# A change to a kernel

A Trainium2 kernel in Tile for eight cores. Each change is traced through the code before it is run; then its result is given, and at the end why.

## The inputs

From the reference program:

~~~python
kernel_name = 'mk_prb_d1_jaxref_r8_ab6775'
_drawn_inputs = setup_float32
def setup_float32(seed: int=0):
    np.random.seed(seed)
    _w = jnp.asarray
    def _L0_attn_setup():
        import jax, jax.numpy as jnp
        import numpy as np
        NUM_HEADS = 16
        PAD_ID = 0.0
        key = jax.random.key(0)
        ks = jax.random.split(key, 9)
        B, T, C = (2, 256, 128)
        x = jax.random.normal(ks[0], (B, T, C), dtype=jnp.float32)
        lim = (6.0 / (C + C)) ** 0.5
        def w(k):
            return jax.random.uniform(k, (C, C), dtype=jnp.float32, minval=-lim, maxval=lim)
        def b(k):
            return jax.random.uniform(k, (C,), dtype=jnp.float32)
        return {'x': x, 'wq_w': w(ks[1]), 'wq_b': b(ks[2]), 'wk_w': w(ks[3]), 'wk_b': b(ks[4]), 'wv_w': w(ks[5]), 'wv_b': b(ks[6]), 'wo_w': w(ks[7]), 'wo_b': b(ks[8])}
    _L0_attn_in = _L0_attn_setup()
    def _L0_ffn_setup():
        import jax, jax.numpy as jnp
        import numpy as np
        N_EXP = 8
        TOP_K = 2
        CAPACITY_FACTOR = 1.25
        key = jax.random.key(0)
        ks = jax.random.split(key, 5)
        B, T, D = (4, 128, 128)
        H = 4 * D
        E = N_EXP
        x = jax.random.normal(ks[0], (B, T, D), jnp.float32)
        gate_w = jax.random.normal(ks[1], (D, E), jnp.float32) * 0.02
        c_fc = jax.random.normal(ks[2], (E, D, H), jnp.float32) * 0.02
        fc_bias = jnp.zeros((E, 1, H), jnp.float32)
        c_proj = jax.random.normal(ks[3], (E, H, D), jnp.float32) * 0.02
        proj_bias = jnp.zeros((E, 1, D), jnp.float32)
        return dict(x=x, gate_w=gate_w, c_fc=c_fc, fc_bias=fc_bias, c_proj=c_proj, proj_bias=proj_bias)
    _L0_ffn_in = _L0_ffn_setup()
    _d = {'L0_attn_x': _L0_attn_in['x'], 'L0_attn_wq_w': _L0_attn_in['wq_w'], 'L0_attn_wq_b': _L0_attn_in['wq_b'], 'L0_attn_wk_w': _L0_attn_in['wk_w'], 'L0_attn_wk_b': _L0_attn_in['wk_b'], 'L0_attn_wv_w': _L0_attn_in['wv_w'], 'L0_attn_wv_b': _L0_attn_in['wv_b'], 'L0_attn_wo_w': _L0_attn_in['wo_w'], 'L0_attn_wo_b': _L0_attn_in['wo_b'], 'L0_ffn_gate_w': _L0_ffn_in['gate_w'], 'L0_ffn_c_fc': _L0_ffn_in['c_fc'], 'L0_ffn_fc_bias': _L0_ffn_in['fc_bias'], 'L0_ffn_c_proj': _L0_ffn_in['c_proj'], 'L0_ffn_proj_bias': _L0_ffn_in['proj_bias']}
    _x0 = _d['L0_attn_x']
    _d['L0_attn_x'] = jax.random.normal(jax.random.fold_in(jax.random.key(0), 1), (8, 512, 128), dtype=_x0.dtype)
    del _x0
    return _d
def setup_float32(seed=0):
    import zlib
    import numpy as np
    out = dict(_drawn_inputs(seed))
    spreads = {'L0_ffn_fc_bias': (0.0, 0.625), 'L0_ffn_proj_bias': (0.0, 0.1)}
    factors = {'L0_attn_wk_b': 8.0}
    for name, (base, spread) in spreads.items():
        noise = np.random.default_rng([zlib.crc32(name.encode()), seed]).standard_normal(out[name].shape)
        drawn = base * np.exp(spread * noise) if base else spread * noise
        out[name] = jnp.asarray(drawn.astype(out[name].dtype))
    for name, factor in factors.items():
        out[name] = (out[name] * factor).astype(out[name].dtype)
    return out
def setup_inputs():
    return {k: jnp.asarray(v).astype(jnp.bfloat16) for k, v in setup_float32(0).items()}
~~~

## The kernel

This version passes the check below.

~~~python
from contextlib import ExitStack
import numpy as np
import concourse.bass as bass
import concourse.tile as tile
from concourse import mybir
from concourse.libnrt import (
    PhysicalAddress,
    get_dma_mask_from_physical,
    logical_to_physical_core_id,
)
F32 = mybir.dt.float32
BF = mybir.dt.bfloat16
U32 = mybir.dt.uint32
F16 = mybir.dt.float16
ALU = mybir.AluOpType
ACTF = mybir.ActivationFunctionType
AX = mybir.AxisListType
ET = mybir.EngineType
GROUPS = [list(range(8))]
ALL = ("core_a", "core_b", "hbm")
C0 = 192
HC = C0 // 2
NS = 8 * C0
def input_shard_spec():
    return {"L0_attn_x": (ALL, None, None)}
def b3(ap, shape, pat, **kw):
    return ap.rearrange(pat, **kw).to_broadcast(shape)
def kernel(tc, ins, outs):
    nc = tc.nc
    x = ins["L0_attn_x"]
    out = outs[0]
    CAP = 1280.0
    SCALE = 8 ** -0.5
    LIM = (80.0 / SCALE) ** 2 / 128
    V_ = nc.vector
    G_ = nc.gpsimd
    A_ = nc.scalar
    T_ = nc.tensor
    lt = np.zeros((8, 8), np.float32)
    for p in range(8):
        lt[p, :p] = 1.0
    lt_dram = nc.inline_tensor(lt, name="lt_tab")
    yd = nc.dram_tensor("yd", [NS, 128], BF)
    with (
        tc.sbuf_pool(name="const", bufs=1) as cp,
        tc.sbuf_pool(name="work", bufs=1) as wp,
        tc.sbuf_pool(name="pp", bufs=5) as pp,
        tc.psum_pool(name="psS", bufs=2) as psS,
        tc.psum_pool(name="psV", bufs=1) as psV,
        tc.psum_pool(name="psM", bufs=1) as psM,
        tc.psum_pool(name="psG", bufs=2) as psG,
        tc.manual_schedule(),
        ExitStack() as stack,
    ):
        Y = wp.tile([HC, 16, 128], BF, name="Y")
        Yg = wp.tile([128, 2, 4, 128], BF, name="Yg")
        xgT = wp.tile([128, NS], BF, name="xgT")
        fin = [wp.tile([128, 256], BF, name=f"fin{h}") for h in range(2)]
        acc = wp.tile([128, 4, 128], F32, name="acc")
        NG = 13
        units = [("x", n) for n in range(NG)] + [("g", e) for e in range(8)] + [("x", n) for n in range(NG, 32)]
        live = {}
        hs = {}
        pvs = {}
        def pre_unit(u):
            if u >= len(units):
                return
            kind, n = units[u]
            S = psS.tile([128, 4, 256], F32, name="S", tag="S")
            live[u] = [S, None]
            if kind == "x":
                j, g, kt = n // 8, n % 8 // 4, n % 4
                for i in range(2):
                    if j < 2:
                        q_ = QM[:, :, 128 * j:128 * (j + 1)]
                    else:
                        q_ = QM[:, :, 256:512].rearrange("c i (b p) -> c i b p", p=128)[:, :, :, 64 * (j - 2):64 * (j - 1)]
                    T_.matmul(S[:, 2 * i:2 * i + 2, :].rearrange("p a b -> p (a b)"),
                              lhsT=KM[2 * g + i][:, 128 * kt:128 * (kt + 1)], rhs=q_, start=True, stop=True)
            else:
                for t in range(4):
                    T_.matmul(S[:, t, 0:C0], lhsT=W1[:, n, t:512:4], rhs=xgT[:, C0 * n:C0 * (n + 1)],
                              start=True, stop=True)
        def act_unit(u):
            kind, n = units[u]
            S = live[u][0]
            if kind == "x":
                P = pp.tile([128, 8, 128], BF, name="P", tag="P")
                A_.activation(P[:].rearrange("p h q -> p (h q)"), S[:].rearrange("p a b -> p (a b)"), ACTF.Exp,
                              scale=SCALE if n else sc0[:])
            else:
                P = pp.tile([128, 4, C0], BF, name="H", tag="H")
                A_.activation(P[:], S[:, :, 0:C0], ACTF.Gelu)
            live[u][1] = P
        def post_unit(u):
            kind, n = units[u]
            P = live.pop(u)[1]
            if kind == "x":
                j, g, kt = n // 8, n % 8 // 4, n % 4
                if n % 8 == 0:
                    pvs[j] = psV.tile([128, 16, 9], F32, name="pv", tag="pv")
                for i in range(8):
                    h = 8 * g + i
                    T_.matmul(pvs[j][:, h, :], lhsT=P[:, i, :], rhs=V[:, kt, h, :],
                              start=(n % 8 == 0 and i == 0), stop=(kt == 3), skip_group_check=True)
            else:
                hs[n] = P
        def y_half(q):
            n, hf = q // 2, q % 2
            if q % 4 == 0:
                pvs["y"] = psG.tile([HC, 4, 128], F32, name="y", tag="g")
            y = pvs["y"]
            for t in range(4):
                T_.matmul(y[:, q % 4, :], lhsT=hs[n][:, t, HC * hf:HC * (hf + 1)], rhs=W2[:, n, t, :],
                          start=(t == 0), stop=(t == 3))
            if q % 4 == 3:
                e2 = n // 2
                V_.tensor_tensor(Y[:, 4 * e2:4 * e2 + 4, :].rearrange("p (e f) d -> p e f d", f=2),
                                 y[:].rearrange("p (e f) d -> p e f d", f=2),
                                 b3(pb[0:HC, 2 * e2:2 * e2 + 2, :], [HC, 2, 2, 128], "p e (o d) -> p e o d", o=1), op=ALU.add)
                nc.sync.dma_start(out=yd[4 * HC * e2:4 * HC * (e2 + 1), :].rearrange("(c p) d -> p c d", p=HC),
                                  in_=Y[:, 4 * e2:4 * e2 + 4, :])
        ot = {}
        def fin1(j, half=2):
            pv = pvs[j]
            if half != 1:
                ot[j] = wp.tile([128, 16, 8], BF, name=f"o{j}")
            sl = [slice(0, 8), slice(8, 16), slice(0, 16)][half]
            n = sl.stop - sl.start
            rec = wp.tile([128, 16], F32, name=f"rec{j}{half}")
            V_.reciprocal(rec[:, sl], pv[:, sl, 8])
            V_.tensor_tensor(ot[j][:, sl, :], pv[:, sl, 0:8], b3(rec[:, sl], [128, n, 8], "p (h o) -> p h o", o=1), op=ALU.mult)
        def fin2(j):
            pso = psM.tile([128, 128], BF, name="pso", tag="m")
            T_.transpose(pso[:], ot[j][:].rearrange("p h d -> p (h d)"), ident[:])
            oT = wp.tile([128, 128], BF, name=f"oT{j}")
            V_.tensor_scalar(oT[:], pso[:], colsT[:, 1:2], None, op0=ALU.add)
            ot[j] = oT
        def fin3(j):
            psa = psM.tile([128, 256], F32, name="psa", tag="m")
            if j < 2:
                T_.matmul(psa[:, 0:128], lhsT=ot[j][:], rhs=WT[:, 3, :], start=True, stop=True)
                V_.scalar_tensor_tensor(acc[:, j, :], psa[:, 0:128], good[:], acc[:, j, :], op0=ALU.mult, op1=ALU.add)
            else:
                sl = slice(64 * (j - 2), 64 * (j - 1))
                for b in range(2):
                    T_.matmul(psa[sl, 128 * b:128 * (b + 1)], lhsT=ot[j][:, 64 * b:64 * (b + 1)], rhs=WT[:, 3, :],
                              start=True, stop=True)
                V_.scalar_tensor_tensor(fin[1][sl, :], psa[sl, :], good[sl, :], acc[sl, 2:4, :].rearrange("p j d -> p (j d)"),
                                        op0=ALU.mult, op1=ALU.add)
        eps = cp.tile([128, 1], F32, name="eps")
        V_.memset(eps[:], 1e-5)
        ones = cp.tile([128, 128], BF, name="ones")
        V_.memset(ones[:], 1.0)
        eps4 = cp.tile([128, 4], F32, name="eps4")
        V_.memset(eps4[:], 1e-5)
        mhalf = cp.tile([128, 4], F32, name="mhalf")
        V_.memset(mhalf[:], -0.5)
        scr = cp.tile([128, 1], F32, name="scr")
        A_.activation(scr[:], eps[:], ACTF.Exp)
        KM = [wp.tile([128, 512], BF, name=f"KM{r}") for r in range(4)]
        QM = wp.tile([128, 4, 512], BF, name="QM")
        V_.memset(KM[0][:], 0.0)
        V_.memset(KM[1][:], 0.0)
        outbuf = [cp.tile([128, 8, 256], BF, name=f"outbuf{h}") for h in range(2)]
        V_.memset(outbuf[0][:], 0.0)
        onesf = cp.tile([128, 128], F32, name="onesf")
        V_.memset(onesf[:], 1.0)
        good = cp.tile([128, 1], F32, name="good")
        V_.memset(good[:], 1.0)
        ident = cp.tile([128, 128], BF, name="ident")
        G_.memset(ident[:], 0.0)
        G_.affine_select(out=ident[:], in_=ident[:], compare_op=ALU.not_equal, fill=1.0, base=0,
                         pattern=[[-1, 128]], channel_multiplier=1)
        hm = cp.tile([128, 16], F32, name="hm")
        G_.memset(hm[:], 1.0)
        G_.affine_select(out=hm[:], in_=hm[:], compare_op=ALU.is_ge, fill=0.0, base=0,
                         pattern=[[-8, 16]], channel_multiplier=1)
        G_.affine_select(out=hm[:], in_=hm[:], compare_op=ALU.is_ge, fill=0.0, base=7,
                         pattern=[[8, 16]], channel_multiplier=-1)
        hm4 = cp.tile([128, 4], F32, name="hm4")
        V_.tensor_reduce(hm4[:], hm[:].rearrange("p (r i) -> p i r", i=4), axis=AX.X, op=ALU.add)
        hx = cp.tile([128, 4, 128], BF, name="hx")
        G_.tensor_copy(hx[:], b3(hm4[:], [128, 4, 128], "p (h o) -> p h o", o=1))
        X = cp.tile([128, 4, 128], BF, name="X")
        nc.sync.dma_start(out=X[:], in_=x[:, :, :].rearrange("a (p j) c -> p (a j) c", j=4))
        W4 = [cp.tile([128, 128], BF, name=f"W4{i}") for i in range(4)]
        colb = cp.tile([128, 2], BF, name="colb")
        gw = cp.tile([128, 8], BF, name="gw")
        nc.sync.dma_start(out=W4[0][:], in_=ins["L0_attn_wq_w"][:, :])
        nc.sync.dma_start(out=W4[1][:], in_=ins["L0_attn_wk_w"][:, :])
        nc.sync.dma_start(out=colb[:, 0:1], in_=ins["L0_attn_wq_b"][:].rearrange("(c o) -> c o", o=1))
        nc.sync.dma_start(out=W4[2][:], in_=ins["L0_attn_wv_w"][:, :])
        nc.sync.dma_start(out=gw[:], in_=ins["L0_ffn_gate_w"][:, :])
        nc.sync.dma_start(out=W4[3][:], in_=ins["L0_attn_wo_w"][:, :])
        nc.sync.dma_start(out=colb[:, 1:2], in_=ins["L0_attn_wv_b"][:].rearrange("(c o) -> c o", o=1))
        W1 = cp.tile([128, 8, 512], BF, name="W1")
        W1b = cp.tile([128, 8, 512], BF, name="W1b")
        nc.sync.dma_start(out=W1[127:128, :, :], in_=ins["L0_ffn_fc_bias"][:, :, :].rearrange("e o h -> o e h"))
        for h in range(2):
            sl = slice(4 * h, 4 * h + 4)
            nc.sync.dma_start(out=W1[0:127, sl, :], in_=ins["L0_ffn_c_fc"][sl, 0:127, :].rearrange("e d h -> d e h"))
            nc.sync.dma_start(out=W1b[0:127, sl, :],
                              in_=ins["L0_ffn_c_fc"][sl, 127:128, :].rearrange("e o h -> o e h").broadcast_to([127, 4, 512]))
        px = psS.tile([128, 2, 512], F32, name="px", tag="S")
        pst = psV.tile([128, 4, 128], BF, name="pst", tag="pv")
        pK = psG.tile([128, 512], F32, name="pK", tag="g")
        psw = psG.tile([128, 4, 128], BF, name="psw", tag="g")
        pA = psM.tile([128, 128], F32, name="pA", tag="m")
        st = wp.tile([128, 4, 6], F32, name="st")
        mv = wp.tile([128, 4, 2], F32, name="mv")
        rstd = wp.tile([128, 4], F32, name="rstd")
        ve = wp.tile([128, 4], F32, name="ve")
        xn = wp.tile([128, 4, 128], BF, name="xn")
        xT = wp.tile([128, 512], BF, name="xT")
        xnT = wp.tile([128, 512], BF, name="xnT")
        qT = wp.tile([128, 512], BF, name="qT")
        colsT = cp.tile([128, 2], F32, name="colsT")
        WT = cp.tile([128, 4, 128], BF, name="WT")
        S48 = [128, 4, 8]
        S248 = [128, 2, 4, 8]
        pre = wp.tile(S248, F32, name="pre")
        rsum = wp.tile([128, 16], F32, name="rsum")
        hmR = wp.tile([128, 16], BF, name="hmR")
        sq = wp.tile([128, 512], BF, name="sq")
        junk = wp.tile([128, 64], F32, name="junk")
        viol = wp.tile([128, 2], F32, name="viol")
        sc0 = wp.tile([128, 1], F32, name="sc0")
        ok0 = wp.tile([128, 1], F32, name="ok0")
        hm4s = wp.tile([128, 4], F32, name="hm4s")
        psg = px[:, 1, 0:40].rearrange("p (j e) -> p j e", e=8)
        def rpow(a, b):
            G_.tensor_tensor(ve[:, a:b], mv[:, a:b, 1], eps4[:, a:b], op=ALU.add)
            G_.tensor_tensor(rstd[:, a:b], ve[:, a:b], mhalf[:, a:b], op=ALU.pow)
        def warmup(n, o=pK):
            for _ in range(n):
                T_.matmul(o[:, 0:128], lhsT=ones[:], rhs=ones[:], start=True, stop=True)
        def qmask(i, a, b):
            V_.tensor_scalar(QM[:, i, a:b], qT[:, a:b], hm4s[:, i:i + 1], None, op0=ALU.mult)
        def kmask(r):
            G_.tensor_copy(KM[r][32 * r:32 * r + 32, :], kb[32 * r:32 * r + 32, :])
        def norm(j, eng=V_):
            eng.tensor_scalar(xn[:, j, :], X[:, j, :], mv[:, j, 0:1], rstd[:, j:j + 1],
                              op0=ALU.subtract, op1=ALU.mult)
            if j < 3:
                T_.transpose(pst[:, j, :], xn[:, j, :], ident[:])
        warmup(17)
        for j in range(4):
            T_.matmul(px[:, 0, 128 * j:128 * (j + 1)], lhsT=X[:, j, :], rhs=ident[:], start=True, stop=True)
        for i in range(2):
            T_.transpose(psw[:, i, :], W4[i][:], ident[:])
        warmup(8)
        V_.bn_stats(st[:, 0, :], X[:, 0, :])
        V_.bn_aggr(mv[:, 0, :], st[:, 0, :])
        rpow(0, 1)
        A_.copy(WT[:, 0:2, :], psw[:, 0:2, :])
        for j in range(1, 4):
            V_.bn_stats(st[:, j, :], X[:, j, :])
        for j in range(1, 4):
            V_.bn_aggr(mv[:, j, :], st[:, j, :])
        rpow(1, 4)
        T_.matmul(px[:, 1, 128:256], lhsT=WT[:, 1, :], rhs=WT[:, 1, :], start=True, stop=True)
        norm(0)
        T_.transpose(psw[:, 2, :], W4[2][:], ident[:])
        warmup(2)
        V_.tensor_copy(colsT[:, 0:1], colb[:, 0:1])
        V_.tensor_reduce(rsum[:], px[:, 1, 128:256].rearrange("p (h d) -> p h d", d=8), axis=AX.X, op=ALU.add,
                         apply_absolute_value=True)
        V_.tensor_copy(xnT[:, 0:128], pst[:, 0, :])
        T_.matmul(pK[:, 0:128], lhsT=WT[:, 1, :], rhs=xnT[:, 0:128], start=True, stop=True)
        T_.matmul(pA[:], lhsT=WT[:, 0, :], rhs=xnT[:, 0:128], start=True, stop=True)
        A_.copy(xT[:], px[:, 0, :])
        for j in range(4):
            T_.matmul(psg[:, j, :], lhsT=xT[:, 128 * j:128 * (j + 1)], rhs=gw[:], start=True, stop=True)
        T_.matmul(psg[:, 4, :], lhsT=ones[:], rhs=gw[:], start=True, stop=True)
        for r in range(2):
            A_.copy(KM[r][32 * r:32 * r + 32, 0:128], pK[32 * r:32 * r + 32, 0:128])
        A_.copy(WT[:, 2, :], psw[:, 2, :])
        V_.memset(pre[:, :, 0, :], 0.0)
        V_.tensor_tensor(hmR[:], rsum[:], hm[:], op=ALU.mult)
        norm(1)
        V_.tensor_scalar(qT[:, 0:128], pA[:], colsT[:, 0:1], None, op0=ALU.add)
        A_.activation(sq[:, 0:128], qT[:, 0:128], ACTF.Square)
        lgs = wp.tile([128, 5, 8], F32, name="lgs")
        A_.copy(lgs[:], psg[:])
        norm(2)
        norm(3, G_)
        T_.transpose(pst[:, 3, :], xn[:, 3, :], ident[:])
        V_.tensor_tensor(QM[:, :, 0:128], b3(qT[:, 0:128], [128, 4, 128], "p (o q) -> p o q", o=1), hx[:], op=ALU.mult)
        T_.matmul(px[:, 1, 64:80], lhsT=sq[:, 0:128], rhs=hmR[:], start=True, stop=True)
        V_.tensor_scalar(junk[:, 0:16], px[:, 1, 64:80], LIM, 0.0, op0=ALU.is_gt, op1=ALU.add, accum_out=viol[:, 0:1])
        pre_unit(0)
        T_.matmul(px[:, 1, 80:81], lhsT=onesf[:], rhs=viol[:, 0:1], start=True, stop=True)
        km = wp.tile([128, 4], F32, name="km")
        V = wp.tile([128, 4, 16, 9], BF, name="V")
        V_.tensor_copy(xnT[:, 128:512], pst[:, 1:4, :].rearrange("p a b -> p (a b)"))
        T_.matmul(pK[:, 128:512], lhsT=WT[:, 1, :], rhs=xnT[:, 128:512], start=True, stop=True)
        V_.tensor_tensor(km[:], X[:, :, 0], mv[:, :, 0], op=ALU.not_equal)
        V_.tensor_scalar(sc0[:], px[:, 1, 80:81], 0.5, SCALE, op0=ALU.is_lt, op1=ALU.mult)
        V_.tensor_scalar(ok0[:], px[:, 1, 80:81], 0.5, None, op0=ALU.is_lt)
        for r in range(2):
            V_.tensor_scalar(KM[r][32 * r:32 * r + 32, 128:256], pK[32 * r:32 * r + 32, 128:256],
                             ok0[32 * r:32 * r + 32, :], None, op0=ALU.mult)
        V_.tensor_copy(V[:, :, :, 8], b3(km[:], [128, 4, 16], "p (j o) -> p j o", o=1))
        warmup(5, pA)
        pre_unit(1)
        T_.transpose(psw[:, 3, :], W4[3][:], ident[:])
        kb = wp.tile([128, 512], BF, name="kb")
        V_.tensor_scalar(kb[:], pK[:], ok0[:], None, op0=ALU.mult)
        for r in range(2):
            V_.tensor_copy(KM[r][32 * r:32 * r + 32, 256:512], kb[32 * r:32 * r + 32, 256:512])
        V_.tensor_copy(WT[:, 3, :], psw[:, 3, :])
        lg = wp.tile(S48, F32, name="lg")
        V_.scalar_tensor_tensor(lg[:], mv[:, :, 0:1].to_broadcast(S48), -1.0, lgs[:, 4:5, :].to_broadcast(S48),
                                op0=ALU.mult, op1=ALU.mult)
        psv = psM.tile([128, 4, 128], F32, name="psv", tag="m")
        for j in range(4):
            T_.matmul(psv[:, j, :], lhsT=xnT[:, 128 * j:128 * (j + 1)], rhs=WT[:, 2, :], start=True, stop=True)
        def vcols():
            V_.tensor_scalar(V[:, 0, :, 0:8], psv[:, 0, :].rearrange("p (h d) -> p h d", d=8),
                             km[:, 0:1], None, op0=ALU.mult)
            V_.tensor_tensor(V[:, 1:4, :, 0:8], psv[:, 1:4, :].rearrange("p j (h d) -> p j h d", d=8),
                             b3(km[:, 1:4], [128, 3, 16, 8], "p (j h d) -> p j h d", h=1, d=1), op=ALU.mult)
        def route_q():
            psq = psG.tile([128, 384], F32, name="psq", tag="g")
            T_.matmul(psq[:], lhsT=WT[:, 0, :], rhs=xnT[:, 128:512], start=True, stop=True)
            V_.tensor_scalar(qT[:, 128:512], psq[:], colsT[:, 0:1], None, op0=ALU.add)
        upper = cp.tile([128, 128], BF, name="upper")
        G_.affine_select(out=upper[:], in_=ones[:], compare_op=ALU.is_gt, fill=0.0, base=0,
                         pattern=[[1, 128]], channel_multiplier=-1)
        iota8 = cp.tile([128, 8], F32, name="iota8")
        G_.iota(iota8[:], pattern=[[1, 8]], base=0, channel_multiplier=0, allow_small_or_imprecise_dtypes=True)
        rowno = cp.tile([128, C0], F16, name="rowno")
        G_.iota(rowno[:], pattern=[[1, C0]], base=1, channel_multiplier=0, allow_small_or_imprecise_dtypes=True)
        bo = cp.tile([128, 128], BF, name="bo")
        nc.sync.dma_start(out=bo[:], in_=ins["L0_attn_wo_b"][:].rearrange("(o c) -> o c", o=1).broadcast_to([128, 128]))
        W2 = cp.tile([128, 8, 4, 128], BF, name="W2")
        nc.sync.dma_start(out=W2[:], in_=ins["L0_ffn_c_proj"][:, :, :].rearrange("e (p t) d -> p e t d", t=4))
        pb = cp.tile([128, 8, 128], BF, name="pb")
        nc.sync.dma_start(out=pb[:], in_=ins["L0_ffn_proj_bias"][:, :, :].rearrange("e o d -> o e d").broadcast_to([128, 8, 128]))
        pid = nc.sync.partition_id()
        ltm = cp.tile([128, 8], F32, name="ltm")
        nc.sync.dma_start(out=ltm[:], in_=lt_dram[bass.ds(pid, 1), :].broadcast_to([128, 8]))
        m8 = wp.tile([128, 4, 8], F32, name="m8")
        i8 = wp.tile([128, 4, 8], U32, name="i8")
        i8f = wp.tile([128, 2, 4], F32, name="i8f")
        oh = wp.tile(S248, F32, name="oh")
        tot = wp.tile([128, 2, 8], BF, name="tot")
        lower = wp.tile([128, 2, 8], F32, name="lower")
        mine = wp.tile([1, 18], F32, name="mine")
        V_.memset(mine[:, 17:18], 0.0)
        slot = wp.tile([128, 2, 4], F32, name="slot")
        vk = wp.tile([128, 2, 4], F32, name="vk")
        gidx = wp.tile([128, 2, 4], U32, name="gidx")
        xs = wp.tile([128, 4, 128], BF, name="xs")
        G = wp.tile([128, 4, NS], BF, name="G")
        ohs = wp.tile(S48, F32, name="ohs")
        rsel = wp.tile(S48, F32, name="rsel")
        keep = wp.tile(S248, F32, name="keep")
        over = wp.tile([1, 8, 9], F32, name="over")
        nbad = wp.tile([1, 1], F32, name="nbad")
        bad = wp.tile([1, 1], U32, name="bad")
        every = wp.tile([1, 8, 18], F32, name="every")
        dl = wp.tile([128, 4], F32, name="dl")
        ed = wp.tile([128, 4], F32, name="ed")
        wk = wp.tile([128, 2, 4], F32, name="wk")
        wf = wp.tile([128, 2, 4], F32, name="wf")
        for r in (2, 3):
            G_.memset(KM[r][:], 0.0)
        def w1_bias(t):
            sl = slice(2 * t, 2 * t + 2)
            G_.tensor_tensor(W1[0:127, sl, :], W1[0:127, sl, :], W1b[0:127, sl, :], op=ALU.subtract)
        G_.tensor_copy(xs[:], xn[:])
        G_.memset(xs[:, :, 127:128], 1.0)
        kmask(2)
        kmask(3)
        w1_bias(0)
        w1_bias(1)
        G_.memset(outbuf[1][:], 0.0)
        w1_bias(2)
        w1_bias(3)
        def route_a():
            vcols()
            V_.tensor_tensor(lg[:], lg[:], lgs[:, 0:4, :], op=ALU.add)
            for j in range(4):
                V_.max(m8[:, j, :], lg[:, j, :])
            V_.tensor_tensor(dl[:], m8[:, :, 1], m8[:, :, 0], op=ALU.subtract)
            for j in range(4):
                V_.max_index(i8[:, j, :], m8[:, j, :], lg[:, j, :])
            V_.tensor_tensor(dl[:], dl[:], rstd[:], op=ALU.mult)
        def route_a2():
            V_.tensor_copy(i8f[:].rearrange("p k j -> p j k"), i8[:, :, 0:2])
            V_.tensor_tensor(sq[:, 128:320], qT[:, 128:320], qT[:, 128:320], op=ALU.mult)
            V_.tensor_tensor(oh[:], b3(iota8[:], S248, "p (a b e) -> p a b e", a=1, b=1),
                             b3(i8f[:], S248, "p k (j o) -> p k j o", o=1), op=ALU.is_equal)
            V_.tensor_tensor(sq[:, 320:512], qT[:, 320:512], qT[:, 320:512], op=ALU.mult)
            V_.tensor_copy(pre[:, :, 1, :], oh[:, :, 0, :])
            V_.tensor_tensor(pre[:, :, 2, :], oh[:, :, 0, :], oh[:, :, 1, :], op=ALU.add)
            V_.tensor_tensor(ohs[:], oh[:, 0], oh[:, 1], op=ALU.add)
            V_.tensor_tensor(pre[:, :, 3, :], pre[:, :, 2, :], oh[:, :, 2, :], op=ALU.add)
            V_.tensor_copy(colsT[:, 1:2], colb[:, 1:2])
            V_.tensor_tensor(tot[:], pre[:, :, 3, :], oh[:, :, 3, :], op=ALU.add)
        def route_b():
            psc = psM.tile([128, 2, 16], F32, name="psc", tag="m")
            pz = psG.tile([128, 64], F32, name="pz", tag="g")
            pvs["pz"] = pz
            for j in range(3):
                T_.matmul(pz[:, 16 * j:16 * (j + 1)], lhsT=sq[:, 128 * (j + 1):128 * (j + 2)], rhs=hmR[:], start=True, stop=True)
            T_.matmul(psc[:, 0, :], lhsT=upper[:], rhs=tot[:].rearrange("p k e -> p (k e)"), start=True, stop=True)
            T_.matmul(psc[:, 1, :], lhsT=ones[:], rhs=tot[:].rearrange("p k e -> p (k e)"), start=True, stop=True)
            V_.tensor_scalar(junk[:, 16:64], pz[:, 0:48], LIM, viol[:, 0:1], op0=ALU.is_gt, op1=ALU.add, accum_out=viol[:, 1:2])
            V_.tensor_copy(lower[:], psc[:, 0, :].rearrange("p (k e) -> p k e", k=2))
            V_.tensor_copy(mine[:].rearrange("p (k e) -> p k e", k=2)[:, :, 0:8], psc[0:1, 1, :].rearrange("p (k e) -> p k e", k=2))
            V_.tensor_tensor(pre[:], pre[:], b3(lower[:], S248, "p k (o e) -> p k o e", o=1), op=ALU.add)
            a48 = wp.tile(S48, F32, name="a48")
            V_.tensor_tensor(a48[:], pre[:, 0], pre[:, 1], op=ALU.add)
            V_.scalar_tensor_tensor(rsel[:], a48[:], 1.0, ohs[:], op0=ALU.add, op1=ALU.mult)
        def route_b2():
            pz = pvs["pz"]
            T_.matmul(pz[:, 48:49], lhsT=onesf[:], rhs=viol[:, 1:2], start=True, stop=True)
            V_.tensor_scalar(hm4s[:], pz[:, 48:49].to_broadcast([128, 4]), 0.5, None, op0=ALU.is_lt)
            V_.tensor_scalar(mine[:, 8:9], pz[0:1, 48:49], 1000.0, None, op0=ALU.mult)
            V_.tensor_tensor(hm4s[:], hm4s[:], hm4[:], op=ALU.mult)
            for i in range(4):
                qmask(i, 128, 256)
            hot(0, (0,))
        def route_c():
            tmp2 = wp.tile(S248, F32, name="tmp2")
            V_.tensor_tensor(tmp2[:], oh[:], b3(rsel[:], S248, "p (o j) e -> p o j e", o=1), op=ALU.mult)
            V_.tensor_reduce(vk[:], tmp2[:], axis=AX.X, op=ALU.add)
            V_.scalar_tensor_tensor(slot[:], i8f[:], float(C0), vk[:], op0=ALU.mult, op1=ALU.add)
            V_.tensor_scalar(vk[:], vk[:], float(C0), None, op0=ALU.is_le)
            V_.scalar_tensor_tensor(gidx[:], slot[:], 1.0, vk[:], op0=ALU.subtract, op1=ALU.mult)
        def hot(t, js=range(4)):
            for j in js:
                for e in (2 * t, 2 * t + 1):
                    V_.tensor_scalar(G[:, j, C0 * e:C0 * (e + 1)], rowno[:], rsel[:, j, e:e + 1], None, op0=ALU.is_equal)
        def moe_in(t, js):
            n = 2 * C0
            for j in js:
                if j == 0:
                    pvs["xg"] = psG.tile([128, n], F32, name=f"psxg{t}", tag="g")
                T_.matmul(pvs["xg"][:], lhsT=xs[:, j, :], rhs=G[:, j, n * t:n * (t + 1)], start=(j == 0), stop=(j == 3))
                if j == 3:
                    V_.tensor_copy(xgT[:, n * t:n * (t + 1)], pvs["xg"][:])
        def exchange(cc):
            inc = cc.remote_dma_broadcast_einops(every[:], mine[:], remote_sem=cc.sems[3], repeat="R p f -> S p R f")
            cc.wait_inc(cc.sems[3], inc, acquire=[every[:]])
            G_.tensor_tensor(acc[:], X[:], b3(bo[:], [128, 4, 128], "p (o c) -> p o c", o=1), op=ALU.add)
        def weights_a():
            A_.activation(ed[:], dl[:], ACTF.Exp)
        def weights_b():
            V_.tensor_scalar(wk[:, 1, :], ed[:], 1.0, None, op0=ALU.add)
            V_.reciprocal(wk[:, 0, :], wk[:, 1, :])
            V_.tensor_tensor(wk[:, 1, :], wk[:, 0, :], ed[:], op=ALU.mult)
            pse = psM.tile([128, 8, 18], F32, name="pse", tag="m")
            T_.matmul(pse[:].rearrange("p r e -> p (r e)"), lhsT=onesf[0:1, :], rhs=every[:].rearrange("p r e -> p (r e)"),
                      start=True, stop=True)
            cnt = wp.tile([128, 8, 18], F32, name="cnt")
            V_.tensor_tensor(cnt[:], pse[:], b3(ltm[:], [128, 8, 18], "p (r o) -> p r o", o=1), op=ALU.mult)
            base9 = wp.tile([128, 2, 9], F32, name="base")
            base = base9[:, :, 0:8]
            V_.tensor_reduce(base9[:].rearrange("p k e -> p (k e)"), cnt[:].rearrange("p r e -> p e r"), axis=AX.X, op=ALU.add)
            tot1 = wp.tile([128, 8], F32, name="tot1")
            V_.tensor_reduce(tot1[:], pse[:, :, 0:8].rearrange("p r e -> p e r"), axis=AX.X, op=ALU.add)
            V_.tensor_tensor(base9[:, 1, 0:8], base9[:, 1, 0:8], tot1[:], op=ALU.add)
            V_.tensor_tensor(keep[:], pre[:], b3(base, S248, "p k (o e) -> p k o e", o=1), op=ALU.add)
            V_.tensor_scalar(keep[:], keep[:], CAP, None, op0=ALU.is_lt)
            V_.tensor_tensor(keep[:], keep[:], oh[:], op=ALU.mult)
            V_.tensor_reduce(wf[:], keep[:], axis=AX.X, op=ALU.add)
            V_.tensor_tensor(wf[:], wf[:], wk[:], op=ALU.mult)
            V_.scalar_tensor_tensor(wf[:], wf[:], good[:], vk[:], op0=ALU.mult, op1=ALU.mult)
        def check():
            V_.tensor_tensor(over[:], every[:, :, 0:9], every[:, :, 9:18], op=ALU.add)
            V_.tensor_scalar(over[:], over[:], C0 + 0.5, 0.0, op0=ALU.is_gt, op1=ALU.add, accum_out=nbad[:])
            V_.tensor_scalar(bad[:], nbad[:], 0.5, None, op0=ALU.is_gt)
        def fallback():
            flag = nc.values_load(bad[0:1, 0:1], min_val=0, max_val=1)
            with tc.If(flag == 1, preferred_fallthrough_block=False):
                weights_b()
                wt = wp.tile(S48, F32, name="wt")
                for k in range(2):
                    V_.tensor_tensor(keep[:, k], keep[:, k], b3(wk[:, k, :], S48, "p (j o) -> p j o", o=1), op=ALU.mult)
                V_.tensor_tensor(wt[:], keep[:, 0], keep[:, 1], op=ALU.add)
                V_.memset(good[:], 0.0)
                V_.tensor_tensor(acc[:], X[:], b3(bo[:], [128, 4, 128], "p (o c) -> p o c", o=1), op=ALU.add)
                pen = wp.tile([128, 4], F32, name="pen")
                V_.tensor_scalar(pen[:], km[:], 1.0, 1e30, op0=ALU.subtract, op1=ALU.mult)
                D = wp.tile([128, 4, 128], BF, name="D")
                for j in range(4):
                    V_.tensor_scalar(D[:, j, :], ident[:], pen[:, j:j + 1], None, op0=ALU.mult)
                pT = psG.tile([128, 4, 128], BF, name="pT", tag="g")
                for j in range(4):
                    T_.transpose(pT[:, j, :], xs[:, j, :], ident[:])
                xsT = wp.tile([128, 512], BF, name="xsT")
                V_.tensor_copy(xsT[:], pT[:].rearrange("p j t -> p (j t)"))
                KS = wp.tile([128, 4, 512], BF, name="KS")
                QS = wp.tile([128, 4, 512], BF, name="QS")
                O = wp.tile([128, 4, 4, 4, 8], BF, name="OS")
                V5 = V[:].rearrange("p t (r i) d -> p t r i d", i=4)
                pk = psG.tile([128, 512], F32, name="pk", tag="g")
                T_.matmul(pk[:], lhsT=WT[:, 1, :], rhs=xnT[:], start=True, stop=True)
                pq = psG.tile([128, 512], F32, name="pq", tag="g")
                T_.matmul(pq[:], lhsT=WT[:, 0, :], rhs=xnT[:], start=True, stop=True)
                qb = wp.tile([128, 512], BF, name="qb")
                V_.tensor_scalar(qb[:], pq[:], colsT[:, 0:1], None, op0=ALU.add)
                V_.memset(KS[:], 0.0)
                for r in range(4):
                    V_.tensor_copy(KS[32 * r:32 * r + 32, r, :], pk[32 * r:32 * r + 32, :])
                    V_.tensor_scalar(QS[:, r, :], qb[:], hm4[:, r:r + 1], None, op0=ALU.mult)
                with tc.For_i(0, 4, 1) as r, tc.For_i(0, 4, 1) as j:
                    for i in range(4):
                        S = psG.tile([128, 512], F32, name="Sg", tag="g")
                        T_.matmul(S[:], lhsT=QS[:, i, bass.ds(j * 128, 128)], rhs=KS[:, bass.ds(r, 1), :].rearrange("p o k -> p (o k)"),
                                  start=True, stop=False)
                        T_.matmul(S[:], lhsT=ones[:], rhs=D[:].rearrange("p j t -> p (j t)"), start=False, stop=True)
                        m = wp.tile([128, 2], F32, name="ms")
                        den = wp.tile([128, 1], F32, name="dens")
                        V_.tensor_reduce(m[:, 0:1], S[:], axis=AX.X, op=ALU.max)
                        V_.tensor_scalar(m[:, 1:2], m[:, 0:1], -SCALE, None, op0=ALU.mult)
                        P = wp.tile([128, 512], BF, name="Ps")
                        A_.activation(P[:], S[:], ACTF.Exp, bias=m[:, 1:2], scale=SCALE, accum_out=den[:])
                        pP = psG.tile([128, 4, 128], BF, name="pP", tag="g")
                        for kt in range(4):
                            T_.transpose(pP[:, kt, :], P[:, 128 * kt:128 * (kt + 1)], ident[:])
                        PT = wp.tile([128, 4, 128], BF, name="PTs")
                        V_.tensor_copy(PT[:], pP[:])
                        po = psM.tile([128, 8], F32, name="po", tag="m")
                        for kt in range(4):
                            T_.matmul(po[:], lhsT=PT[:, kt, :], rhs=V5[:, kt, bass.ds(r, 1), i, 0:8].rearrange("p o d -> p (o d)"),
                                      start=(kt == 0), stop=(kt == 3))
                        V_.reciprocal(den[:], den[:])
                        V_.tensor_scalar(O[:, bass.ds(j, 1), bass.ds(r, 1), i, :].rearrange("p a b d -> p (a b d)"),
                                         po[:], den[:], None, op0=ALU.mult)
                for j in range(4):
                    pso = psM.tile([128, 128], BF, name="pso", tag="m")
                    T_.transpose(pso[:], O[:, j].rearrange("p r i d -> p (r i d)"), ident[:])
                    oT = wp.tile([128, 128], BF, name="oTs")
                    V_.tensor_scalar(oT[:], pso[:], colsT[:, 1:2], None, op0=ALU.add)
                    psa = psM.tile([128, 128], F32, name="psa", tag="m")
                    T_.matmul(psa[:], lhsT=oT[:], rhs=WT[:, 3, :], start=True, stop=True)
                    V_.tensor_tensor(acc[:, j, :], acc[:, j, :], psa[:], op=ALU.add)
                with tc.For_i(0, 8, 1) as e:
                    H = wp.tile([128, 4, 512], BF, name="Hs")
                    for t in range(4):
                        S = psG.tile([128, 512], F32, name="Sg", tag="g")
                        T_.matmul(S[:], lhsT=W1[:, bass.ds(e, 1), t:512:4].rearrange("p o h -> p (o h)"), rhs=xsT[:],
                                  start=True, stop=True)
                        A_.activation(H[:, t, :], S[:], ACTF.Gelu)
                    for j in range(4):
                        py = psG.tile([128, 128], F32, name="py", tag="g")
                        for t in range(4):
                            T_.matmul(py[:], lhsT=H[:, t, 128 * j:128 * (j + 1)],
                                      rhs=W2[:, bass.ds(e, 1), t, :].rearrange("p o d -> p (o d)"), start=(t == 0), stop=(t == 3))
                        yt = wp.tile([128, 128], F32, name="yt")
                        V_.tensor_tensor(yt[:], py[:], pb[:, bass.ds(e, 1), :].rearrange("p o d -> p (o d)"), op=ALU.add)
                        V_.scalar_tensor_tensor(acc[:, j, :], yt[:], wt[:, j, bass.ds(e, 1)], acc[:, j, :], op0=ALU.mult, op1=ALU.add)
        def gather():
            for j in range(4):
                for k in range(2):
                    G_.indirect_dma_start(Yg[:, k, j, :], None, yd[:, :],
                                          bass.IndirectOffsetOnAxis(gidx[:, k, j:j + 1], 0))
        def combine(j, last):
            V_.scalar_tensor_tensor(acc[:, j, :], Yg[:, 0, j, :], wf[:, 0, j:j + 1], acc[:, j, :], op0=ALU.mult, op1=ALU.add)
            o_ = fin[j // 2][:, 128 * (j % 2):128 * (j % 2 + 1)] if last else acc[:, j, :]
            V_.scalar_tensor_tensor(o_, Yg[:, 1, j, :], wf[:, 1, j:j + 1], acc[:, j, :], op0=ALU.mult, op1=ALU.add)
        def ship(h):
            b = min(h, 1)
            sl = [slice(0, 128), slice(0, 64), slice(64, 128)][h]
            for arm in tc.SwitchCoreId([ET.Pool], n=256):
                r = arm.logical % 8
                src = logical_to_physical_core_id(arm.logical, arm.node_id_4, trn_type="TRN2")
                dst = logical_to_physical_core_id(arm.logical - r, arm.node_id_4, trn_type="TRN2")
                pa = PhysicalAddress.from_phys(dst)
                cc.remote_dma(outbuf[b][sl, r, :], fin[b][sl, :], remote_sem=cc.sems[h], pid=pa.pnc,
                              routing_id=arm.pa.rid, dma_engine_mask=get_dma_mask_from_physical(src, dst))
                if r == 0:
                    n = 0
                    for rr in range(8):
                        s2 = logical_to_physical_core_id(arm.logical + rr, arm.node_id_4, trn_type="TRN2")
                        n += bin(get_dma_mask_from_physical(s2, dst)).count("1")
                    cc.wait_inc(cc.sems[h], n, acquire=[outbuf[b][sl, :, :]])
            ov = out[:, :, :].rearrange("r (p q) c -> p r (q c)", p=128)
            nc.sync.dma_start(out=ov[sl, :, 256 * b:256 * (b + 1)], in_=outbuf[b][sl, :, :])
        route_a()
        cc = stack.enter_context(tc.collective(replica_groups=GROUPS, sems=4,
                                               shared_outs=[every[:], outbuf[0][:], outbuf[1][:]]))
        xu = {n: u for u, (k, n) in enumerate(units) if k == "x"}
        gu = {n: u for u, (k, n) in enumerate(units) if k == "g"}
        hooks = {}
        def at(u, f, *a):
            hooks.setdefault(u, []).append((f, a))
        at(0, route_q)
        at(0, route_a2)
        at(3, route_b)
        at(4, route_b2)
        at(4, exchange, cc)
        at(4, hot, 0, (1, 2, 3))
        at(6, hot, 1, (0, 1))
        at(7, fin1, 0)
        at(7, moe_in, 0, (0,))
        at(8, hot, 1, (2, 3))
        at(8, moe_in, 0, (1,))
        at(9, moe_in, 0, (2, 3))
        at(9, hot, 2)
        at(10, moe_in, 1, (0, 1))
        at(11, moe_in, 1, (2, 3))
        at(11, hot, 3, (0, 1))
        at(12, moe_in, 2, range(4))
        at(12, hot, 3, (2, 3))
        at(14, moe_in, 3, (0, 1))
        at(15, moe_in, 3, (2, 3))
        at(15, lambda: [qmask(i, 256, 512) for i in range(4)])
        at(13, fin2, 0)
        at(14, fin3, 0)
        at(6, weights_a)
        at(gu[2], route_c)
        at(xu[15], fin1, 1)
        at(xu[15] + 2, fin2, 1)
        at(xu[15] + 3, fin3, 1)
        at(xu[23], fin1, 2)
        at(xu[23] + 2, fin2, 2)
        at(xu[15] + 4, weights_b)
        at(gu[5], check)
        last = len(units) - 1
        at(last - 5, combine, 0, True)
        at(last - 4, combine, 1, True)
        at(last - 4, ship, 0)
        at(last - 3, fin1, 3, 0)
        at(last - 3, combine, 2, False)
        at(last - 2, combine, 3, False)
        at(last - 2, fin3, 2)
        at(last - 1, ship, 1)
        q = 0
        for u, n in enumerate((0, 0, 1, 1, 2, 2, 2, 4, 2, 1, 1)):
            for _ in range(n):
                at(gu[0] + u, y_half, q)
                q += 1
        at(gu[7] + 3, gather)
        at(gu[7], fallback)
        for u in range(len(units)):
            act_unit(u)
            pre_unit(u + 2)
            post_unit(u)
            for f, a_ in hooks.get(u, []):
                f(*a_)
        fin1(3, 1)
        fin2(3)
        fin3(3)
        ship(2)
~~~

## The check

Each version is built for the chip and then run in the instruction-level simulator with its race detector on. The run must end, and the outputs must be finite and agree with the reference within bounds. A version can fail by a data race, a semaphore race, a deadlock, NaN or inf, wrong values, a read of memory that it has not written, or a refusal by the build. The simulator fills memory that was never written with NaN and refuses most reads of bytes that still belong to an earlier tile. Tile gives a tile its slot at its first write; tiles of one tag take their slots in the order in which the code first writes them, while other ready work may be reordered; a deadlock over slots is found when the kernel is built.

## Change 1, to the kernel above

~~~diff
--- before.py
+++ after.py
@@ -45,6 +45,7 @@
         tc.sbuf_pool(name="const", bufs=1) as cp,
         tc.sbuf_pool(name="work", bufs=1) as wp,
         tc.sbuf_pool(name="pp", bufs=5) as pp,
+        tc.sbuf_pool(name="hp", bufs=8) as hp,
         tc.psum_pool(name="psS", bufs=2) as psS,
         tc.psum_pool(name="psV", bufs=1) as psV,
         tc.psum_pool(name="psM", bufs=1) as psM,
@@ -89,7 +90,7 @@
                 A_.activation(P[:].rearrange("p h q -> p (h q)"), S[:].rearrange("p a b -> p (a b)"), ACTF.Exp,
                               scale=SCALE if n else sc0[:])
             else:
-                P = pp.tile([128, 4, C0], BF, name="H", tag="H")
+                P = hp.tile([128, 4, C0], BF, name="H", tag="H")
                 A_.activation(P[:], S[:, :, 0:C0], ACTF.Gelu)
             live[u][1] = P
         def post_unit(u):
@@ -237,8 +238,8 @@
                 T_.matmul(o[:, 0:128], lhsT=ones[:], rhs=ones[:], start=True, stop=True)
         def qmask(i, a, b):
             V_.tensor_scalar(QM[:, i, a:b], qT[:, a:b], hm4s[:, i:i + 1], None, op0=ALU.mult)
-        def kmask(r):
-            G_.tensor_copy(KM[r][32 * r:32 * r + 32, :], kb[32 * r:32 * r + 32, :])
+        def kmask(r, a, b):
+            G_.tensor_copy(KM[r][32 * r:32 * r + 32, a:b], kb[32 * r:32 * r + 32, a:b])
         def norm(j, eng=V_):
             eng.tensor_scalar(xn[:, j, :], X[:, j, :], mv[:, j, 0:1], rstd[:, j:j + 1],
                               op0=ALU.subtract, op1=ALU.mult)
@@ -298,27 +299,26 @@
         V_.tensor_tensor(km[:], X[:, :, 0], mv[:, :, 0], op=ALU.not_equal)
         V_.tensor_scalar(sc0[:], px[:, 1, 80:81], 0.5, SCALE, op0=ALU.is_lt, op1=ALU.mult)
         V_.tensor_scalar(ok0[:], px[:, 1, 80:81], 0.5, None, op0=ALU.is_lt)
-        for r in range(2):
-            V_.tensor_scalar(KM[r][32 * r:32 * r + 32, 128:256], pK[32 * r:32 * r + 32, 128:256],
-                             ok0[32 * r:32 * r + 32, :], None, op0=ALU.mult)
-        V_.tensor_copy(V[:, :, :, 8], b3(km[:], [128, 4, 16], "p (j o) -> p j o", o=1))
+        def kearly(c):
+            sl = slice(128 * c, 128 * c + 128)
+            for r in range(2):
+                V_.tensor_scalar(KM[r][32 * r:32 * r + 32, sl], pK[32 * r:32 * r + 32, sl], ok0[32 * r:32 * r + 32, :],
+                                 None, op0=ALU.mult)
+        kearly(1)
         warmup(5, pA)
         pre_unit(1)
         T_.transpose(psw[:, 3, :], W4[3][:], ident[:])
-        kb = wp.tile([128, 512], BF, name="kb")
-        V_.tensor_scalar(kb[:], pK[:], ok0[:], None, op0=ALU.mult)
-        for r in range(2):
-            V_.tensor_copy(KM[r][32 * r:32 * r + 32, 256:512], kb[32 * r:32 * r + 32, 256:512])
-        V_.tensor_copy(WT[:, 3, :], psw[:, 3, :])
-        lg = wp.tile(S48, F32, name="lg")
-        V_.scalar_tensor_tensor(lg[:], mv[:, :, 0:1].to_broadcast(S48), -1.0, lgs[:, 4:5, :].to_broadcast(S48),
-                                op0=ALU.mult, op1=ALU.mult)
+        kearly(2)
         psv = psM.tile([128, 4, 128], F32, name="psv", tag="m")
         for j in range(4):
             T_.matmul(psv[:, j, :], lhsT=xnT[:, 128 * j:128 * (j + 1)], rhs=WT[:, 2, :], start=True, stop=True)
+        V_.tensor_scalar(V[:, 0, :, 0:8], psv[:, 0, :].rearrange("p (h d) -> p h d", d=8),
+                         km[:, 0:1], None, op0=ALU.mult)
+        V_.tensor_copy(V[:, :, :, 8], b3(km[:], [128, 4, 16], "p (j o) -> p j o", o=1))
+        kearly(3)
+        kb = wp.tile([128, 512], BF, name="kb")
+        V_.tensor_scalar(kb[:], pK[:], ok0[:], None, op0=ALU.mult)
         def vcols():
-            V_.tensor_scalar(V[:, 0, :, 0:8], psv[:, 0, :].rearrange("p (h d) -> p h d", d=8),
-                             km[:, 0:1], None, op0=ALU.mult)
             V_.tensor_tensor(V[:, 1:4, :, 0:8], psv[:, 1:4, :].rearrange("p j (h d) -> p j h d", d=8),
                              b3(km[:, 1:4], [128, 3, 16, 8], "p (j h d) -> p j h d", h=1, d=1), op=ALU.mult)
         def route_q():
@@ -341,6 +341,7 @@
         pid = nc.sync.partition_id()
         ltm = cp.tile([128, 8], F32, name="ltm")
         nc.sync.dma_start(out=ltm[:], in_=lt_dram[bass.ds(pid, 1), :].broadcast_to([128, 8]))
+        lg = wp.tile(S48, F32, name="lg")
         m8 = wp.tile([128, 4, 8], F32, name="m8")
         i8 = wp.tile([128, 4, 8], U32, name="i8")
         i8f = wp.tile([128, 2, 4], F32, name="i8f")
@@ -372,15 +373,17 @@
             G_.tensor_tensor(W1[0:127, sl, :], W1[0:127, sl, :], W1b[0:127, sl, :], op=ALU.subtract)
         G_.tensor_copy(xs[:], xn[:])
         G_.memset(xs[:, :, 127:128], 1.0)
-        kmask(2)
-        kmask(3)
+        for a, b in ((0, 128), (128, 512)):
+            for r in (2, 3):
+                kmask(r, a, b)
         w1_bias(0)
         w1_bias(1)
-        G_.memset(outbuf[1][:], 0.0)
         w1_bias(2)
-        w1_bias(3)
         def route_a():
             vcols()
+            V_.tensor_copy(WT[:, 3, :], psw[:, 3, :])
+            V_.scalar_tensor_tensor(lg[:], mv[:, :, 0:1].to_broadcast(S48), -1.0, lgs[:, 4:5, :].to_broadcast(S48),
+                                    op0=ALU.mult, op1=ALU.mult)
             V_.tensor_tensor(lg[:], lg[:], lgs[:, 0:4, :], op=ALU.add)
             for j in range(4):
                 V_.max(m8[:, j, :], lg[:, j, :])
@@ -431,10 +434,10 @@
             V_.scalar_tensor_tensor(slot[:], i8f[:], float(C0), vk[:], op0=ALU.mult, op1=ALU.add)
             V_.tensor_scalar(vk[:], vk[:], float(C0), None, op0=ALU.is_le)
             V_.scalar_tensor_tensor(gidx[:], slot[:], 1.0, vk[:], op0=ALU.subtract, op1=ALU.mult)
-        def hot(t, js=range(4)):
+        def hot(t, js=range(4), eng=V_):
             for j in js:
                 for e in (2 * t, 2 * t + 1):
-                    V_.tensor_scalar(G[:, j, C0 * e:C0 * (e + 1)], rowno[:], rsel[:, j, e:e + 1], None, op0=ALU.is_equal)
+                    eng.tensor_scalar(G[:, j, C0 * e:C0 * (e + 1)], rowno[:], rsel[:, j, e:e + 1], None, op0=ALU.is_equal)
         def moe_in(t, js):
             n = 2 * C0
             for j in js:
@@ -445,8 +448,11 @@
                     V_.tensor_copy(xgT[:, n * t:n * (t + 1)], pvs["xg"][:])
         def exchange(cc):
             inc = cc.remote_dma_broadcast_einops(every[:], mine[:], remote_sem=cc.sems[3], repeat="R p f -> S p R f")
+            hot(3, eng=G_)
+            w1_bias(3)
             cc.wait_inc(cc.sems[3], inc, acquire=[every[:]])
             G_.tensor_tensor(acc[:], X[:], b3(bo[:], [128, 4, 128], "p (o c) -> p o c", o=1), op=ALU.add)
+            G_.memset(outbuf[1][:], 0.0)
         def weights_a():
             A_.activation(ed[:], dl[:], ACTF.Exp)
         def weights_b():
@@ -605,9 +611,7 @@
         at(9, hot, 2)
         at(10, moe_in, 1, (0, 1))
         at(11, moe_in, 1, (2, 3))
-        at(11, hot, 3, (0, 1))
         at(12, moe_in, 2, range(4))
-        at(12, hot, 3, (2, 3))
         at(14, moe_in, 3, (0, 1))
         at(15, moe_in, 3, (2, 3))
         at(15, lambda: [qmask(i, 256, 512) for i in range(4)])
@@ -621,7 +625,7 @@
         at(xu[23], fin1, 2)
         at(xu[23] + 2, fin2, 2)
         at(xu[15] + 4, weights_b)
-        at(gu[5], check)
+        at(gu[2], check)
         last = len(units) - 1
         at(last - 5, combine, 0, True)
         at(last - 4, combine, 1, True)
@@ -632,7 +636,7 @@
         at(last - 2, fin3, 2)
         at(last - 1, ship, 1)
         q = 0
-        for u, n in enumerate((0, 0, 1, 1, 2, 2, 2, 4, 2, 1, 1)):
+        for u, n in enumerate((0, 0, 1, 1, 1, 1, 2, 5, 3, 2)):
             for _ in range(n):
                 at(gu[0] + u, y_half, q)
                 q += 1
~~~

### Trace

1. The diff in order.
 - New pool `hp`, bufs=8; tag "H" moves there from `pp` (5 slots).
 - `kmask` takes columns a:b.
 - `kearly(c)` writes KM[0] and KM[1] in blocks 1, 2 and 3 straight from pK. The ones column of V moves down, the copy of `WT[:, 3, :]` and the `lg` product move into `route_a`, and V block 0 moves out of `vcols`.
 - `kb` is still made from pK, but later. `lg` is allocated lower.
 - The `kmask` calls are split in two column ranges. `w1_bias(3)` and `G_.memset(outbuf[1][:], 0.0)` leave the prologue.
 - `hot` gets an engine. `exchange` gains `hot(3, eng=G_)` and `w1_bias(3)` before its wait, and the outbuf[1] memset after it.
 - The vector `hot(3)` hooks go. `check` moves from gu[5] to gu[2].
 - The `y_half` counts become (0,0,1,1,1,1,2,5,3,2).

2. H slots. A tile is 4*192*2 = 1536 B, and eight against five adds 4608 B. Const is about 41 KiB, work about 66 KiB, P 10 KiB and H 12 KiB, far below the 208 KiB in the Trainium skill's SBUF page. There are eight g units, so each H tile has a slot of its own and none is reused.

3. Keys. Is each column written before its matmul? KM[0:2] columns 0:128 come from `A_.copy`, and kearly(1) precedes `pre_unit(1)` (kt=1). `pre_unit(2)` and `pre_unit(3)` run in the main loop after kearly(2) and kearly(3). KM[2] and KM[3] are cleared on Pool, then filled over 0:128 and 128:512, which together are the old range. `kb` is complete before either copy. Covered.

4. V, WT and lg. V block 0 is multiplied after the four psv matmuls; blocks 1:4 are in `vcols`, the first call in `route_a`; column 8 is written before it. `WT[:, 3, :]` is first read in fin3 or the fallback, long after `route_a`. psw stays live until `route_a`, and `route_q` asks for its "g" tile only in hook 0, after that. pK's last read is `kb`, earlier still. `lg` is written in `route_a` by the product and then the add. Nothing is read unwritten.

5. `hot(3, eng=G_)`. Operands are rowno, rsel and G, all SBUF, so Pool may touch them; the same instruction form runs on Pool in `norm(3, G_)`. rsel comes from `route_b` at unit 3, and the hook is at unit 4. It fills G columns 1152:1536, which moe_in(3) first reads at unit 14. `w1_bias(3)` writes W1 experts 6 and 7; `pre_unit` of expert 6 runs at unit 17. Tile orders both.

6. `check` at gu[2] = 15 reads `every`, acquired at unit 4. Nothing that the exchange wait needs lies behind this vector work. Its only output is `bad`, read in `fallback`. Closed.

7. The outbuf[1] memset. Can a peer's ship(1) land in core 0's outbuf[1] before core 0 clears it? Core 0 sends `mine` first and clears outbuf[1] only after its own `cc.wait_inc(cc.sems[3], ...)`. A peer's receipt of `mine` therefore does not prove that the clear has happened, and ship(0) gives no reply. In the earlier version the memset preceded the entry to the collective. The printed lines give no order from core 0's memset to a peer's later remote write. In time the gap is nearly the whole main loop, so this is a possible race, dependent on how the detector treats different cores.

8. The `y_half` schedule. gu[0] = 13 and gu[7] = 20. The counts sum to 16, as before. Running totals by u: u2 1, u3 2, u4 3, u5 4, u6 6, u7 11, u8 14, u9 16. Operands: at u7 the highest q is 10, which needs hs[5], present. At u9 q=15 needs hs[7], present. `gather` is at unit 23, after unit 22. Data is in order.

9. Which "g" tiles are open at `fallback`, hook of unit 20? That hook list holds the five y_half calls first (q = 6..10), then `fallback`, since `at(gu[7], fallback)` is registered later. q=7 closes the second y tile with its vector add. q=8 opens a third: `pvs["y"] = psG.tile(... tag="g")`. q=8, 9 and 10 write it. Its reader is the add under `q % 4 == 3`, at q=11, which is now in unit 21. The old totals were 1, 2, 4, 6, 8, 12 at u2..u7, so q=11 ran before `fallback` and no y tile was open there.

10. The body of the `tc.If` with psG at bufs=2 and one slot held by the third y tile. pT takes the other slot, once the second y tile's add has released it. `V_.tensor_copy(xsT[:], pT...)` frees it. `pk` takes it by its matmul. Next is `T_.matmul(pq[:], ...)`, the first write of another "g" tile. Its slot can come only from y or from pk.
 - y: its last write and its add are at q=11, after the If, and an If block is scheduled as a unit, so outside work cannot enter it.
 - pk: its last readers are `V_.tensor_copy(KS[32 * r:32 * r + 32, r, :], pk[...])`. On the vector queue they stand behind `V_.tensor_scalar(qb[:], pq[:], ...)`, which needs pq's matmul.

11. Could those pk copies move ahead of the qb instruction? They do not depend on qb, so a free scheduler might do it. The kernel is under `tc.manual_schedule()`, which points to each engine keeping its written order. Then pq waits for pk's release, pk's release waits for qb, and qb waits for pq: a cycle. By data and written order alone, the later tiles in the block (Sg, pP, py) need one slot at a time, and pk with pq is the place that needs two.

12. Does the branch not being taken save it? Slots are assigned when the kernel is built, for all traced code, whatever `flag` is at run time. The cycle would be met at build.

13. Weighing. Steps 2 to 6 close. Step 7 leaves an unordered clear against remote writes, which can appear only once a simulation runs. Steps 9 to 11 give a slot cycle that follows from the written order and is met at build, before any data moves. The forecast is a deadlock over psG's two "g" slots between the open y tile, pk and pq; the cross-core race ranks second.

Verdict before the run: it deadlocks (chance of passing: 12 in 100).

### Result

The version deadlocked.

~~~text
concourse.bass_interp.DeadlockException: Deadlock detected!
Tile pT_837 (needed by I-805, BassTileConditionalBlock from kernel.py::485) is waiting for a slot of tag 'g' of pool 'psG' (bufs=2); only 1 of that tag's slots is held (by y_778), but this control-flow block can't start until as many are free as its body uses.
If the tiles on a line above must be live at the same time, raise bufs= for their tag or give some of them another tag.
Core 0, ins I-1064, InstActivation from kernel.py::90 deadlocked waiting for instruction I-805, BassTileConditionalBlock from kernel.py::485 to start in instruction I-1064
Core 0, ins I-1066, InstMatmult from kernel.py::79 deadlocked waiting for instruction I-805, BassTileConditionalBlock from kernel.py::485 to start in instruction I-1066
Core 0, ins I-1067, InstMatmult from kernel.py::79 deadlocked waiting for instruction I-1066, InstMatmult from kernel.py::79 to start in instruction I-1067
Core 0, ins I-1068, InstMatmult from kernel.py::105 deadlocked waiting for instruction I-1064, InstActivation from kernel.py::90 to complete in instruction I-1068
Core 0, ins I-1068, InstMatmult from kernel.py::105 deadlocked waiting for instruction I-1067, InstMatmult from kernel.py::79 to start in instruction I-1068
Core 0, ins I-1069, InstMatmult from kernel.py::105 deadlocked waiting for instruction I-1064, InstActivation from kernel.py::90 to complete in instruction I-1069
Core 0, ins I-1069, InstMatmult from kernel.py::105 deadlocked waiting for instruction I-1068, InstMatmult from kernel.py::105 to start in instruction I-1069
Core 0, ins I-1070, InstMatmult from kernel.py::105 deadlocked waiting for instruction I-1069, InstMatmult from kernel.py::105 to start in instruction I-1070
Core 0, ins I-1070, InstMatmult from kernel.py::105 deadlocked waiting for instruction I-10
~~~

## Trying a fix

Steps 8, 9 and 12 found this: y_778 is the third y tile, opened at q=8 and closed at q=11 after `fallback`. Block I-805 needs both "g" slots before pT_837. The fix lets unit 20 reach q=11. Step 7's unordered clear of outbuf[1] needs moving too.

~~~diff
--- before.py
+++ after.py
@@ -380,4 +380,5 @@
         w1_bias(1)
         w1_bias(2)
+        G_.memset(outbuf[1][:], 0.0)
         def route_a():
             vcols()
@@ -453,5 +454,4 @@
             cc.wait_inc(cc.sems[3], inc, acquire=[every[:]])
             G_.tensor_tensor(acc[:], X[:], b3(bo[:], [128, 4, 128], "p (o c) -> p o c", o=1), op=ALU.add)
-            G_.memset(outbuf[1][:], 0.0)
         def weights_a():
             A_.activation(ed[:], dl[:], ACTF.Exp)
@@ -637,5 +637,5 @@
         at(last - 1, ship, 1)
         q = 0
-        for u, n in enumerate((0, 0, 1, 1, 1, 1, 2, 5, 3, 2)):
+        for u, n in enumerate((0, 0, 1, 1, 1, 1, 2, 6, 2, 2)):
             for _ in range(n):
                 at(gu[0] + u, y_half, q)
~~~

The totals become 12, 14 and 16 at units 20, 21 and 22, so q=11 adds and frees the third y tile before `fallback`, and q=12 opens the next after it. hs[5], hs[6] and hs[7] exist in time. The clear again precedes the entry to the collective. SBUF space is unchanged. The remaining risk is a hidden fault in the moved Pool work, `hot(3, eng=G_)` or `w1_bias(3)`, whose readers come much later. Chance of passing: 86 in 100.

The patched version passed the check.

The patched version passed the check and was not run on a chip. It cures the slot deadlock by moving one `y_half` call from unit 21 to unit 20, and gives up that later place for q = 11. The pass does not prove that the memset move was needed: no run tested it alone, and it takes back one move of the change. Registering `fallback` at unit 22, behind q = 15 and before `gather`, would also leave no y tile open at the block; that was not run.

## Why change 1 failed

As the message puts it for tag 'g', this conditional block can't start until as many slots are free as its body uses. Under `tc.manual_schedule()`, a tile whose last reader is written after the block keeps its slot until the block has run, so when the block needs that slot neither can go first. Before the change, the running total was 12 at the block, a whole number of groups of four, and no such tile was open.

On a chip. The build stops while the instructions are being ordered, so no program exists and nothing reaches a chip.

The trace in hindsight. The forecast was right, and step 9 decided it: y stays open across `fallback`.

Step 10, "pT takes the other slot", is false: the message has pT still waiting and the whole block unstarted. So the pk, pq and qb cycle of steps 10 to 13 was not entered, and the cycle that step 12 expects to be met at build is not the one in the message. Steps 10 and 11 guessed how the builder treats a block.

Step 7, that core 0 clears outbuf[1] "only after its own" `cc.wait_inc`, is false as a statement of time: that call executes nothing by default, and the memset does not touch `every`. The memset still follows the send in the Pool code, so the doubt about a peer's ship(1) stands, and no run tested it. The patched version clears outbuf[1] before the collective is entered, as the kernel did before the change, so it lacks this ordering gap.

To carry over. When work is rescheduled around a Tile conditional block, list the tiles still open at the block in each tag its body uses, and check that the free slots cover what the body needs.
